# A change to a kernel

A Trainium2 kernel in raw Bass. Each change is traced through the code before it is run; then its result is given, and at the end why.

## The inputs

From the reference program:

~~~python
kernel_name = 'mk_xattn_ffn_d2_seqx_r8_b5e570'
~~~

The reference program's inputs, by name, type and shape:

~~~text
x: float32 [8, 256, 128]
ctx_768: float32 [8, 256, 96]
mask_BxS2_bk0: bool [8, 256]
L0_xattn_ln_x_g: float32 [96]
L0_xattn_ln_x_b: float32 [96]
L0_xattn_ln_l_g: float32 [128]
L0_xattn_ln_l_b: float32 [128]
L0_xattn_qn_g: float32 [64]
L0_xattn_kn_g: float32 [64]
L0_xattn_Wq: float32 [128, 128]
L0_xattn_Wkv: float32 [256, 96]
L0_xattn_Wlkv: float32 [256, 128]
L0_xattn_Wo: float32 [128, 128]
L0_xattn_bo: float32 [128]
L0_ffn_wqkv: float32 [2, 128, 1536]
L0_ffn_q_scale: float32 [2, 64]
L0_ffn_k_scale: float32 [2, 64]
L0_ffn_wo: float32 [2, 512, 128]
L0_ffn_ln_g: float32 [2, 128]
L0_ffn_ln_b: float32 [2, 128]
L0_ffn_w1: float32 [2, 128, 682]
L0_ffn_b1: float32 [2, 682]
L0_ffn_w2: float32 [2, 341, 128]
L0_ffn_b2: float32 [2, 128]
L1_xattn_Wq: float32 [128, 512]
L1_xattn_Wk: float32 [96, 512]
L1_xattn_Wv: float32 [96, 512]
L1_xattn_Wo: float32 [512, 128]
L1_xattn_bo: float32 [128]
L1_ffn_clip_x: float32 [1]
L1_ffn_clip_down: float32 [1]
L1_ffn_w_gate: float32 [352, 128]
L1_ffn_w_up: float32 [352, 128]
L1_ffn_w_down: float32 [128, 352]
~~~

## The kernel

This version passes the check below. Parts that the changes do not touch are left out, as marked.

~~~python
from contextlib import ExitStack
import numpy as np
import concourse.bass as bass
from concourse import mybir
from concourse.alu_op_type import AluOpType as ALU
ACT = mybir.ActivationFunctionType
AXX = mybir.AxisListType.X
F32 = mybir.dt.float32
BF16 = mybir.dt.bfloat16
U8 = mybir.dt.uint8
U32 = mybir.dt.uint32
P = 128
B, S, D, DC = 8, 256, 128, 96
T = B * S // P
DH = 64
# ... lines 16 to 18 left out
WINDOW = 64
HID = int(D * 4 * 2 / 3)
DEPTH = 2
IQ = 352
QMAX = 127.0
LN_PARTS = [(0, 4), (4, 8), (8, T)]
COLUMNS_A = 8
BIG = 1e28
ROUND = 1.5 * 2.0 ** 23
HCH = [(0, 128), (128, 128), (256, HID - 256)]
# ... lines 29 to 31 left out
QCH = [(0, 128), (128, 128), (256, IQ - 256)]
A_STEPS = 2
A_UNITS = B * A_STEPS
# ... lines 35 to 51 left out
    for name, at in pieces:
# ... lines 53 to 89 left out
    number("B", b_pieces(B_END, 1, step))
    number("F", f_tail(1, step))
number_groups(1)
C_STEPS = 4
C_UNITS = range(A_UNITS + DEPTH * T, A_UNITS + DEPTH * T + B * C_STEPS)
C_MID = ["W", "k01", "k23", "v1"]
# ... lines 96 to 101 stand in the diff
def c_order():
    order = [(name, 0) for name in C_FIRST] + [("t", 1)]
    for b in range(B):
        for i in range(C_STEPS):
            for name in (C_MID[i], C_END[i]):
                if c_batch(name, b) is not None:
                    order.append((name, c_batch(name, b)))
    return order + [("W", B - 1)]
number("C", c_order())
def program(nc, t_in, out):
    sems = {}
    def sem(name):
        if name not in sems:
            sems[name] = ctx.enter_context(nc.semaphore(name))
        return sems[name]
# ... lines 117 to 120 left out
    with ExitStack() as ctx:
        def sb(name, shape, dt=F32):
            return ctx.enter_context(nc.sbuf_tensor(name, shape, dt))
        PS = ctx.enter_context(nc.psum_tensor("PS", [P, 8, 512], F32))
# ... lines 125 to 127 left out
        hq = big[:].rearrange("p (c t) -> p c t", c=3)
# ... lines 129 to 144 left out
        identb = sb("identb", [P, P], BF16)
# ... lines 146 to 172 left out
        woC = sb("woC", [P, 4, D])
# ... lines 174 to 183 left out
        rtmp = sb("rtmp", [P, 12])
# ... lines 185 to 196 left out
        bstf = sb("bstf", [P, 4, 6])
        mvt = sb("mvt", [P, 4, 2])
        rt = sb("rt", [P, 4])
        zx = sb("zx", [P, 2, D])
        mvh = sb("mvh", [P, 4, 2])
        negr = sb("negr", [P, 1])
# ... lines 203 to 208 left out
        oT = sb("oT", [P, 2, 2, 4, P])
        hs = sb("hs", [P, 4, D])
        h2T = sb("h2T", [P, 2, 512])
        gel = sb("gel", [P, 3, 512])
        hh = sb("hh", [P, 3, 512])
# ... lines 214 to 216 left out
        wqb = sb("wqb", [P, 2, 3, D], BF16)
        wdb = sb("wdb", [D, IQ], BF16)
        wguT = sb("wguT", [P, 2, IQ], BF16)
        wdT = sb("wdT", [P, 3, D], BF16)
# ... lines 221 to 224 left out
        dsc = sb("dsc", [P, D])
        qt = sb("qt", [P, 2, 512])
        zqb = sb("zqb", [P, 512], BF16)
        zqT = hs[:].rearrange("p j d -> p (j d)").bitcast(BF16).rearrange("p (k t) -> p k t", k=2)
        hqb = sb("hqb", [P, 2, 3, 512], BF16)
        am = sb("am", [P, T])
        am2 = sb("am2", [P, 12])
        sc = sb("sc", [P, 16])
        clips = sb("clips", [P, 2])
        yout = rot[:, 0:2].rearrange("p k (j d) -> p k j d", j=4)
        qTB = big[:, 0:2 * 4 * P].rearrange("p (a c s) -> p a c s", a=2, c=4)
        kTB = big[:, 2 * 4 * P:2 * 4 * P + 2 * 4 * (S + WINDOW)].rearrange("p (a c s) -> p a c s", a=2, c=4)
        def psb(k):
            return PS[:, k, :].bitcast(BF16)
        def c_bank(u, par):
            return PS[:, u % 2 * 2 + par, :]
        s_full, nb_full, e_full, p_full, t_full, pT_full = ([sem("%s%d" % (name, par)) for par in range(2)]
                                                            for name in ("scores", "max", "exp", "prob", "turned", "pT"))
        bank_full, bank_free = ([sem("bank_%s%d" % (name, k)) for k in range(3)] for name in ("full", "free"))
        b_v2 = [sem("B_v2_%d" % k) for k in range(4)]
        def a_piece(name, b):
            n = PIECE["A", name, b]
            return PS[:, 5 + n % 3, :], n % 3, n // 3
        def b_piece(name, g):
            n = PIECE["B", name, g]
            return PS[:, 5 + n % 3, :], n % 3, n // 3
        def c_piece(name, f):
            n = PIECE["C", name, f]
            return PS[:, 5 + n % 3, :], n % 3, n // 3
        def f_piece(name, G):
            n = PIECE["F", name, G]
            return PS[:, 5 + n % 3, :], n % 3, n // 3
        def f_bank(G, c, k):
            return PS[:, (G % 4 * 3 + c) % 2 * 2 + k, :]
        block = ctx.enter_context(nc.Block())
        @block.sync
        def _(sp):
            def load(dst, src, name):
                sp.dma_start(dst, src).then_inc(sem(name), 16)
            def row(a):
                return a.rearrange("(o n) -> o n", o=1)
            def col(a):
                return a.rearrange("(n o) -> n o", o=1)
            def load_tokens(part):
                lo, hi = [(0, 4), (4, T)][part]
                for dst, name in ((x, "x"), (ctxs, "ctx_768")):
                    load(dst[:, lo:hi], t_in[name][lo // 2:hi // 2].rearrange("b (j p) d -> p (b j) d", p=P), "ld_tokens%d" % part)
# ... lines 272 to 283 left out
            def later_loads():
# ... lines 285 to 290 left out
                sp.wait_ge(sem("const"), N_CONST)
# ... lines 292 to 321 left out
            def shifted_values(layer, tiles):
                for t in tiles:
                    _, k, turn = b_piece("v", layer * T + t)
                    sp.wait_ge(bank_free[k], 2 * turn + 2)
                    sp.dma_start(V2[DH:P, t % 4, :], V1[0:DH, t % 4, :]).then_inc(b_v2[t % 4], 16)
                    if t % 2:
                        sp.dma_start(V2[0:DH, t % 4, :], V1[DH:P, (t - 1) % 4, :]).then_inc(b_v2[t % 4], 16)
            sp.wait_ge(sem("xeff"), 1)
            gains(1)
            shifted_values(0, range(T))
            projections(1)
            _, k, turn = b_piece("W", T - 1)
            sp.wait_ge(bank_full[k], turn + 1)
            output_weights(1)
            shifted_values(1, range(2))
# ... lines 337 to 347 stand in the diff
            for m in (ident, neghalf, identb, pick, ones):
                nc.gpsimd.memset(m[:], -0.5 if m is neghalf else 1.0 if m is ones else 0.0).then_inc(sem("const0"), 1)
            pool.wait_ge(sem("const0"), 5)
            for m in (ident, identb):
                nc.gpsimd.affine_select(out=m[:], in_=m[:], compare_op=ALU.not_equal, fill=1.0, base=0,
# ... lines 353 to 356 left out
            def rest_of_constants():
                nc.gpsimd.memset(negr[:], -ROUND).then_inc(sem("const"), 1)
                nc.gpsimd.memset(wgu[:, :, 2, :], 1.0).then_inc(sem("const"), 1)
                nc.gpsimd.memset(am2[:], 0.0).then_inc(sem("const"), 1)
# ... lines 361 to 363 left out
            def rsqrt(dst, src, tmp, lift, op, tmp_sem, nth, scale=None):
                if scale is None:
                    ts(tmp, src, lift, None, op).then_inc(sem(tmp_sem), 1)
                else:
                    ts(tmp, src, scale, lift, ALU.mult, op).then_inc(sem(tmp_sem), 1)
                wait_apart(pool,
                           (sem(tmp_sem), nth))
                return tt(dst, tmp, neghalf[:, 0, 0:tmp.shape[1]], ALU.pow)
            for name in ("y_ready", "C_z"):
                pool.sem_inc(sem(name), FIRST)
            def next_input(b):
                pool.wait_ge(sem("C_xst"), b + 1)
                tt(zx[:], x[:, b * 2:b * 2 + 2, :], mvt[:, 0:2, 0:1].broadcast_to([P, 2, D]), ALU.subtract).then_inc(sem("C_xc"), 1)
                rsqrt(rt[:, 0:2], mvt[:, 0:2, 1], rtmp[:, 0:2], 1e-5, ALU.add, "C_xtmp", b + 1).then_inc(sem("C_xr"), 1)
                pool.wait_ge(sem("C_xr"), b + 1)
                pool.wait_ge(sem("C_xc"), b + 1)
                tt(y[:, b * 2:b * 2 + 2, :], zx[:], rt[:, 0:2].unsqueeze(2).broadcast_to([P, 2, D]), ALU.mult) \
                    .then_inc(sem("C_z"), 1)
            def a_rstd(part):
                at = slice(*LN_PARTS[part])
                pool.wait_ge(sem("A_stats"), part + 1)
                ts(ltmp[:, 0, at], mv[:, at, 1], 1.0 + 1e-5, 1e-10, ALU.mult, ALU.add)
                ts(ltmp[:, 1, at], mvc[:, at, 1], 1e-5, None, ALU.add).then_inc(sem("A_ltmp"), 1)
                pool.wait_ge(sem("A_ltmp"), part + 1)
                tt(rstdA[:, :, at], ltmp[:, :, at], neghalf[:, :, at], ALU.pow).then_inc(sem("A_rstd"), 1)
# ... lines 389 to 399 left out
            def a_bias(b):
                pool.wait_ge(sem("A_hn"), b + 1)
                xb = x[:, b * 2:b * 2 + 2, :]
                tt(xb, xb, boA[:].unsqueeze(1).broadcast_to([P, 2, D]), ALU.add).then_inc(sem("A_bias"), 1)
            def a_norm(b):
                pool.wait_ge(sem("A_ss"), 3 * b + 3)
                ts(rtmp[:], ssA[:], 1.0 / DH, 1e-16, ALU.mult, ALU.max).then_inc(sem("A_tmp"), 1)
                pool.wait_ge(sem("A_tmp"), b + 1)
                tt(rsA[:], rtmp[:], neghalf[:, 0, 0:12], ALU.pow).then_inc(sem("A_rs"), 1)
                pool.wait_ge(sem("A_rs"), b + 1)
                for name in ("lat0", "lat1", "ctx"):
                    _, k, turn = a_piece(name, b)
                    pool.wait_ge(bank_free[k], 2 * turn + 2)
# ... lines 413 to 416 left out
                tt(kl, kl, rl[:, :, 2:4].unsqueeze(3).broadcast_to([P, 2, 2, DH]), ALU.mult).then_inc(sem("A_kn"), 1)
                tt(kc, kc, rc.unsqueeze(3).broadcast_to([P, 2, 2, DH]), ALU.mult).then_inc(sem("A_kn"), 1)
                ts(rq[:, b % 3], rl[:, :, 0:2], DH ** -0.5, None, ALU.mult).then_inc(sem("A_rq"), 1)
            def a_next(b):
                pool.wait_ge(sem("A_xst"), b + 1)
                ts(rtmp[:, 0:2], mvt[:, 0:2, 1], 1e-5, None, ALU.add).then_inc(sem("A_xtmp"), 1)
                pool.wait_ge(sem("A_xtmp"), b + 1)
                tt(rt[:, 0:2], rtmp[:, 0:2], neghalf[:, 0, 0:2], ALU.pow).then_inc(sem("A_xr"), 1)
# ... lines 425 to 439 left out
            nc.gpsimd.tensor_copy(bands[:], gel[:, 0:2, :]).then_inc(sem("bands"), 1)
# ... lines 441 to 450 left out
            def b_turned_k(g):
                _, k, turn = b_piece("k", g)
                pool.wait_ge(bank_free[k], 2 * turn + 2)
                r = rot[:, g % 2 * 2, :]
                tt(r, r, rsin[:, 0, :], ALU.add).then_inc(sem("B_ksum"), 1)
                pool.wait_ge(sem("B_kss"), g + 1)
                rsqrt(rsk[:], ss[:, g % 2, 0, :], btmp[:, 0, :], 1e-24, ALU.max, "B_ktmp", g + 1).then_inc(sem("B_krs"), 1)
# ... lines 458 to 460 left out
                tt(r3, r3, rsk[:].unsqueeze(2).broadcast_to([P, H, DH]), ALU.mult).then_inc(sem("B_k"), 1)
            def b_turned_q(g):
                _, k, turn = b_piece("q", g)
                pool.wait_ge(bank_free[k], 2 * turn + 2)
                r = rot[:, g % 2 * 2 + 1, :]
                tt(r, r, rsin[:, 1, :], ALU.add).then_inc(sem("B_q"), 1)
# ... lines 467 to 469 left out
            def f_copy(G):
# ... lines 471 to 474 left out
                pool.wait_ge(bank_free[k], 2 * turn + 2)
                nc.gpsimd.tensor_copy(hs[:, :, 0:DH], y[:, G % 4 * 4:G % 4 * 4 + 4, 0:DH]).then_inc(sem("F_copy"), 1)
            def f_rstd(G):
                pool.wait_ge(sem("F_hst"), G + 1)
                rsqrt(rs[:, 0:4], mvh[:, :, 1], rtmp[:, 0:4], 1e-5, ALU.add, "F_tmp", G + 1).then_inc(sem("F_rs"), 1)
# ... lines 480 to 495 left out
            def c_rstd(f):
                wait_apart(pool,
                           (sem("C_yst"), f + 1))
                rsqrt(rstd[:, 0:2], mvl[:, 0:2, 1], rtmp[:, 0:2], 1e-5, ALU.add, "C_ytmp", f + 1).then_inc(sem("C_yr"), 1)
            def c_bias(f):
                pool.wait_ge(sem("C_hn"), f + 1)
                xb = x[:, f * 2:f * 2 + 2, :]
                tt(xb, xb, boC[:].unsqueeze(1).broadcast_to([P, 2, D]), ALU.add).then_inc(sem("C_bias"), 1)
# ... lines 504 to 507 left out
            for b in range(B):
                if b:
                    next_input(b - 1)
                if b + 2 < B:
                    c_rstd(b + 2)
                    c_bias(b + 2)
# ... lines 514 to 525 stand in the diff
            def a_wait_copied(b, *names):
                for name in names:
                    _, k, turn = a_piece(name, b)
                    pe.wait_ge(bank_free[k], 2 * turn + 2)
            def a_make(name, b):
                ps, k, turn = a_piece(name, b)
                if turn:
                    pe.wait_ge(bank_free[k], 2 * turn)
                if name == "t":
                    pe.wait_ge(sem("A_hn"), b + 1)
                    pe.wait_ge(sem("A_xn"), b + 1)
                    for j in range(2):
                        tr(ps[:, j * P:(j + 1) * P], hn[:, j, :], ident[:])
# ... lines 539 to 557 left out
                else:
                    pe.wait_ge(sem("chain_o_free"), b * A_STEPS + A_STEPS)
# ... lines 560 to 562 left out
            def a_scores(u):
                b, j = u // A_STEPS, u % A_STEPS
                if u >= 2:
                    for par in range(2):
                        pe.wait_ge(pT_full[par], u - 1)
# ... lines 568 to 571 left out
                for par in range(2):
                    at = slice(par * DH, par * DH + DH)
# ... lines 574 to 581 left out
            def a_values(u):
                b = u // A_STEPS
                for par in range(2):
                    pe.wait_ge(pT_full[par], u + 1)
                if u:
                    pe.wait_ge(sem("chain_o_free"), u)
# ... lines 588 to 632 left out
                    pe.wait_ge(sem("chain_o_free"), A_UNITS + g + 1)
# ... lines 634 to 640 left out
            def b_scores(layer, t):
# ... lines 642 to 649 left out
                for c in range(4):
                    for par in range(2):
                        for a in range(2):
                            at, w = slice(par * DH, par * DH + DH), slice(a * WINDOW, a * WINDOW + WINDOW)
# ... lines 654 to 670 left out
                pe.wait_ge(sem("chain_o_free"), A_UNITS + g)
# ... lines 672 to 698 left out
            def f_up(G, c):
# ... lines 700 to 710 left out
                c0, m = HCH[c]
# ... lines 712 to 758 left out
            def c_make(name, f):
                ps, k, turn = c_piece(name, f)
                pe.wait_ge(bank_free[k], 2 * turn)
                if name == "W":
                    pe.wait_ge(sem("chain_o_free"), C_UNITS[f * C_STEPS + C_STEPS - 1] + 1)
                    for j in range(2):
                        for c in range(4):
                            i = mm(ps[:, j * D:(j + 1) * D], oT[:, f % 2, j, c, :], woC[:, c, :], start=(c == 0), stop=(c == 3))
                elif name == "t":
                    pe.wait_ge(sem("C_hn"), f + 1)
                    for j in range(2):
                        i = tr(ps[:, j * P:(j + 1) * P], hn[:, j, :], ident[:])
                elif name[0] == "v":
                    j = int(name[1])
                    i = mm(ps, ctxT[:, f, j * P:(j + 1) * P], wvC[:], start=True, stop=True)
                else:
                    if name[0] == "q":
                        _, kt, turn_t = c_piece("t", f)
                        pe.wait_ge(bank_free[kt], 2 * turn_t + 2)
                    w, src = (wqC, hT[:, 0:S]) if name[0] == "q" else (wkC, ctxT[:, f, :])
                    for n in range(2):
                        c = int(name[1]) + n
                        i = mm(ps[:, n * S:(n + 1) * S], w[:, c * P:(c + 1) * P], src, start=True, stop=True)
                i.then_inc(bank_full[k], 1)
            def c_wait_copied(f, *names):
                for name in names:
                    _, k, turn = c_piece(name, f)
                    pe.wait_ge(bank_free[k], 2 * turn + 2)
            def c_scores(u):
                b, j, g = C_UNITS.index(u) // C_STEPS, u // 2 % 2, u % 2
                if j == 0:
                    c_wait_copied(b, *(("k23", "q23") if g else ("k01", "q01")))
                for par in range(2):
                    pe.wait_ge(pT_full[par], u - 1)
                for n in range(2):
                    for par in range(2):
                        at = slice(par * DH, par * DH + DH)
# ... lines 796 to 805 left out
            def c_values(u):
                b, g = C_UNITS.index(u) // C_STEPS, u % 2
                if u % C_STEPS == 0:
                    c_wait_copied(b, "v0", "v1")
                for par in range(2):
                    pe.wait_ge(pT_full[par], u + 1)
                pe.wait_ge(sem("chain_o_free"), u)
# ... lines 813 to 828 left out
            for name, at in f_front(0, F_LAST[0]):
                b_make(name, 1, at % T)
            pe.wait_ge(sem("F_hh"), 12)
            b_scores(1, 1)
            for name, at in f_front(0, F_LAST[1]):
                b_make(name, 1, at % T)
# ... lines 835 to 840 stand in the diff
            for u in C_UNITS[:2]:
                c_scores(u)
            c_make("t", 1)
            for n, u in enumerate(C_UNITS):
                b, i = n // C_STEPS, n % C_STEPS
                c_turn(u)
                if c_batch(C_MID[i], b) is not None:
# ... lines 848 to 868 stand in the diff
                    pe.wait_ge(sem("D_zT"), g)
                for j in range(4):
                    i = tr(psb(6)[:, j * P:(j + 1) * P], zqb[:, j * P:(j + 1) * P], identb[:])
                i.then_inc(sem("D_T"), 1)
            def d_up(g):
                pe.wait_ge(sem("D_zT"), g + 1)
                for c, (c0, m) in enumerate(QCH):
                    if g >= 1:
                        pe.wait_ge(sem("D_h"), g * 3 + c - 2)
                    for k in range(2):
                        i = mm(PS[0:m, 3 * k + c, :], wguT[:, k, c0:c0 + m], zqT[:, g % 2, :], start=True, stop=True)
# ... lines 880 to 882 left out
            def d_over_partitions(k):
                pe.wait_ge(sem("D_max"), k + 1)
                mm(PS[0:1, 7, 0:P], sc[:, 8 * k:8 * k + 1], ident[:], start=True, stop=True).then_inc(sem("D_row"), 1)
                pe.wait_ge(sem("D_top"), k + 1)
                mm(PS[:, 7, P:P + 1], ones[0:1, :], sc[0:1, 8 * k + 1:8 * k + 2], start=True, stop=True).then_inc(sem("D_all"), 1)
            d_over_partitions(0)
            pe.wait_ge(sem("D_wc"), 4)
# ... lines 890 to 907 stand in the diff
            def a_take(name, b):
                ps, k, turn = a_piece(name, b)
                act.wait_ge(bank_full[k], turn + 1)
                if name == "t":
                    af(hT[:], ps[:, 0:S], ACT.Identity, scale=colA[:, 0:1], bias=colA[:, 1:2])
                    i = af(xnT[:], ps[0:DC, S:2 * S], ACT.Identity, scale=colA[0:DC, 2:3], bias=colA[0:DC, 3:4])
                elif name == "qk":
                    act.wait_ge(sem("gains"), 1)
                    af(qTA[:, b % 2, :], ps[:, 0:S], ACT.Identity, scale=colA[:, 6:7])
                    i = af(kTA[:, b % 2, S:2 * S], ps[:, S:2 * S], ACT.Copy)
                elif name == "kc":
                    i = af(kTA[:, b % 2, 0:S], ps[:, 0:S], ACT.Copy)
# ... lines 920 to 925 left out
                else:
                    j = int(name[3])
                    af(sqA[:, j, :], ps[:, 0:2 * D], ACT.Square).then_inc(sem("A_sq"), 1)
                    i = af(avl[:, b % 3, j, :], ps[:, 0:3 * D], ACT.Copy)
                i.then_inc(bank_free[k], 2)
# ... lines 931 to 935 left out
            def a_copy(u, par):
                act.wait_ge(t_full[par], u + 1)
                af(pT[:, par].rearrange("p n q -> p (n q)"), c_bank(u, par), ACT.Copy).then_inc(pT_full[par], 1)
# ... lines 939 to 969 left out
            def b_take(name, layer, t):
# ... lines 971 to 973 left out
                if name == "t":
                    af(hB[0:DH, b % 2, j * P:(j + 1) * P], ps[0:DH, 0:P], ACT.Copy)
                    af(hB[DH:D, b % 2, j * P + 1:(j + 1) * P + 1], ps[DH:D, 0:P], ACT.Copy).then_inc(bank_free[k], 2)
                elif name in ("k", "q"):
# ... lines 978 to 982 left out
                    af(sq[:, which, :], ps, ACT.Square).then_inc(sem("B_%ssq" % name), 1)
                elif name == "v":
                    af(V1[:, t % 4, :], ps, ACT.Copy).then_inc(bank_free[k], 2)
                else:
                    dst = qTB[:, t % 2, :, :] if name == "qT" else kTB[:, b % 2, :, WINDOW + j * P:WINDOW + (j + 1) * P]
                    af(dst, ps.rearrange("p (c n) -> p c n", c=4), ACT.Copy).then_inc(bank_free[k], 2)
            def b_exps(g, par):
                act.wait_ge(nb_full[par], A_UNITS + g + 1)
                for c in range(4):
                    at = slice(par * 4 + c, par * 4 + c + 1)
                    i = af(pc[:, g % 2, par, c * P:(c + 1) * P], c_bank(g, par)[:, c * P:(c + 1) * P], ACT.Exp,
                           bias=nb[:, g % 2, at], scale=rsq[:, g % 8, 2 * c + par:2 * c + par + 1], accum_out=den[:, g % 2, at])
# ... lines 995 to 1021 left out
            def f_copy(G):
# ... lines 1023 to 1026 left out
                af(h2T[:, G % 2], ps, ACT.Identity, scale=lnB[:, 0:1], bias=lnB[:, 1:2]).then_inc(bank_free[k], 2)
            def f_gelu(G, c):
                c0, m = HCH[c]
                act.wait_ge(sem("F_gate"), G * 3 + c + 1)
                af(gel[0:m, c, :], f_bank(G, c, 1)[0:m, :], ACT.Gelu, bias=b1[0:m, 1, c:c + 1]).then_inc(sem("F_gel"), 1)
# ... lines 1032 to 1048 left out
            def c_exps(u, par):
                act.wait_ge(nb_full[par], u + 1)
                for n in range(2):
                    i = af(pc[:, u % 2, par, n * S:(n + 1) * S], c_bank(u, par)[:, n * S:(n + 1) * S], ACT.Exp,
                           bias=nb[:, u % 2, par * 2 + n:par * 2 + n + 1],
                           accum_out=den[:, u % 2, par * 2 + n:par * 2 + n + 1])
                i.then_inc(e_full[par], 1)
            def c_copy(u, par):
                act.wait_ge(t_full[par], u + 1)
                af(pT[:, par].rearrange("p n q -> p (n q)"), c_bank(u, par), ACT.Copy).then_inc(pT_full[par], 1)
            def c_take(name, f):
# ... lines 1060 to 1069 left out
                i.then_inc(bank_free[k], 2)
# ... lines 1071 to 1092 left out
            for n, u in enumerate(C_UNITS):
# ... lines 1094 to 1101 left out
                if C_MID[i] != "W" and c_batch(C_MID[i], b) is not None:
                    c_take(C_MID[i], c_batch(C_MID[i], b))
                if c_batch(C_END[i], b) is not None:
                    late = C_END[i], c_batch(C_END[i], b)
                if u + 2 in C_UNITS:
                    c_exps(u + 2, 0)
            act.wait_ge(sem("ld_D"), 7 * 16)
            af(sc[:, 2:4], clips[:], ACT.Exp, scale=-1.0).then_inc(sem("D_e"), 1)
            nc.scalar.preload_act_table_set("silu_and_others")
            act.wait_ge(sem("D_scale"), 1)
            def d_copy(g):
# ... lines 1113 to 1119 stand in the diff
            d_tokens(0)
            d_copy(0)
            d_tokens(1)
            for g in range(4):
                for c, (c0, m) in enumerate(QCH):
                    act.wait_ge(sem("D_up"), g * 3 + c + 1)
                    if g >= 1:
                        act.wait_ge(sem("D_h"), g * 3 + c - 2)
                    af(gel[0:m, c, :], PS[0:m, c, :], ACT.Silu, scale=gus[0:m, c:c + 1]).then_inc(sem("D_gate"), 1)
                    if c == 0 and g < 3:
# ... lines 1130 to 1140 stand in the diff
            red = nc.vector.tensor_reduce
            def then(instruction, name, value, step=1):
                which = sem(name) if isinstance(name, str) else name
                instruction.then_inc(which, step)
                wait_apart(dve,
                           (which, value))
            def a_stats(part, lo, hi):
                for t in range(lo, hi):
                    nc.vector.bn_stats(bst[:, t, :], x[:, t, :])
                    i = nc.vector.bn_stats(bst2[:, t, :], ctxs[:, t, :])
                i.then_inc(sem("A_lnbn"), 1)
                dve.wait_ge(sem("A_lnbn"), lo // 4 + 1)
# ... lines 1153 to 1174 left out
            def a_squares(name, b):
# ... lines 1176 to 1179 left out
                red(ssA[:, 4 * n:4 * n + 4], sqA[:, n].rearrange("p (n d) -> p n d", n=4), AXX, ALU.add).then_inc(sem("A_ss"), 1)
            def a_max(u):
                b, j = u // A_STEPS, u % A_STEPS
                for par in range(2):
                    dve.wait_ge(s_full[par], u + 1)
                    red(mx[:, u % 2, par:par + 1], c_bank(u, par).unsqueeze(1), AXX, ALU.max, negate=True).then_inc(sem("A_mx"), 1)
# ... lines 1186 to 1190 left out
            def a_scale(u, par):
# ... lines 1192 to 1195 left out
                ts(pc[:, u % 2, par, :], pc[:, u % 2, par, :], r, None, ALU.mult).then_inc(p_full[par], 1)
            def a_outputs(u):
                dve.wait_ge(sem("chain_o"), u + 1)
                nc.vector.tensor_copy(oT[:, u // A_STEPS % 2, u % A_STEPS, 0, :], PS[:, 4, 0:P]).then_inc(sem("chain_o_free"), 1)
            def a_residual(b):
# ... lines 1201 to 1203 left out
                xb = x[:, b * 2:b * 2 + 2, :]
                tt(xb, ps[:, 0:2 * D].rearrange("p (j d) -> p j d", j=2), xb, ALU.add).then_inc(bank_free[k], 2)
                dve.wait_ge(bank_free[k], 2 * turn + 2)
# ... lines 1207 to 1260 left out
            def magnitudes(t0, t1):
                dve.wait_ge(sem("C_z"), t1 // 2 + FIRST)
                red(am[:, t0:t1], y[:, t0:t1, :], AXX, ALU.max, apply_absolute_value=True).then_inc(sem("C_am"), 1)
# ... lines 1264 to 1286 left out
                    ts(diag[:], ident[:], wsc[:, 6:7], None, ALU.mult).then_inc(sem("D_wq"), 1)
# ... lines 1288 to 1303 left out
            def b_max(g, par):
                dve.wait_ge(s_full[par], A_UNITS + g + 1)
                at = slice(par * 4, par * 4 + 4)
# ... lines 1307 to 1311 left out
            def b_scale(g, par):
                dve.wait_ge(e_full[par], A_UNITS + g + 1)
                at = slice(par * 4, par * 4 + 4)
# ... lines 1315 to 1321 left out
                    .then_inc(sem("chain_o_free"), 1)
# ... lines 1323 to 1387 left out
            def f_gate(G, c):
                if G % 4 + c == 0:
                    dve.wait_ge(sem("ld_w12"), G // 4 * (12 * 16) + 12 * 16)
                c0, m = HCH[c]
# ... lines 1392 to 1395 left out
            def f_residual(G):
                ps, k, turn = f_piece("d", G)
                yb = y[:, G % 4 * 4:G % 4 * 4 + 4, :]
                dve.wait_ge(bank_full[k], turn + 1)
                then(tt(yb, ps.rearrange("p (j d) -> p j d", j=4), yb, ALU.add), bank_free[k], 2 * turn + 2, 2)
                tt(yb, yb, b2[:].unsqueeze(1).broadcast_to([P, 4, D]), ALU.add).then_inc(sem("y_ready"), 2)
# ... lines 1402 to 1428 left out
            def c_sum(f):
                dve.wait_ge(sem("y_ready"), FIRST + DEPTH * B + f // 2 * 2 + 2)
                xb = x[:, f * 2:f * 2 + 2, :]
# ... lines 1432 to 1467 left out
            def c_scale(u, par):
# ... lines 1469 to 1471 left out
                dve.wait_ge(sem("C_rden"), C_UNITS.index(u) * 2 + par + 1)
                for n in range(2):
                    pn = pc[:, u % 2, par, n * S:(n + 1) * S]
                    i = ts(pn, pn, r[:, n:n + 1], None, ALU.mult)
                i.then_inc(p_full[par], 1)
            def c_outputs(u):
                b, j, g = C_UNITS.index(u) // C_STEPS, u // 2 % 2, u % 2
                dve.wait_ge(sem("chain_o"), u + 1)
                nc.vector.tensor_copy(oT[:, b % 2, j, 2 * g:2 * g + 2, :], PS[:, 4, 0:2 * P].rearrange("p (c q) -> p c q", c=2)) \
                    .then_inc(sem("chain_o_free"), 1)
            def c_residual(f):
                ps, k, turn = c_piece("W", f)
                dve.wait_ge(bank_full[k], turn + 1)
                dve.wait_ge(sem("C_bias"), f + 1)
# ... lines 1486 to 1491 stand in the diff
            for par in range(2):
                c_scale(C_UNITS[0], par)
            for par in range(2):
                c_max(C_UNITS[1], par)
            for n, u in enumerate(C_UNITS):
                b, i = n // C_STEPS, n % C_STEPS
                if u + 1 in C_UNITS:
                    for par in range(2):
                        c_scale(u + 1, par)
                if i == 0 and b:
                    c_residual(b - 1)
# ... lines 1503 to 1506 left out
                if u + 2 in C_UNITS:
                    for par in range(2):
                        c_max(u + 2, par)
                c_outputs(u)
                if b == B - 2 and i >= 1:
# ... lines 1512 to 1537 stand in the diff
                red(sc[0:1, c + 1:c + 2], PS[0:1, 7, 0:P], AXX, ALU.max).then_inc(sem("D_top"), 1)
                dve.wait_ge(sem("D_clip"), 4)
                dve.wait_ge(sem("D_all"), k + 1)
                then(stt(sc[:, c + 6:c + 7], PS[:, 7, P:P + 1], 1.0 / QMAX, sc[:, c + 5:c + 6], ALU.mult, ALU.mult),
                     "D_s", 6 + 2 * k)
# ... lines 1543 to 1552 stand in the diff
            d_quant(0)
# ... lines 1554 to 1578 stand in the diff
            def d_round(g):
# ... lines 1580 to 1605 stand in the diff
    t = np.arange(S, dtype=f)
    freqs = t[:, None] * (f(1.0) / f(10000.0) ** (half / f(DH)))[None, :]
    base = (half + f(0.4 * DH)) / f(1.4 * DH)
    scale = base[None, :] ** ((t - S // 2) / f(WINDOW // 2))[:, None]
    two = lambda a: np.concatenate([a, a], -1)
    cos, sin, scale = two(np.cos(freqs)), two(np.sin(freqs)), two(scale)
# ... lines 1612 to 1642 left out
~~~

## The check

Each version is built for the chip and then run in the instruction-level simulator with its race detector on. The run must end, and the outputs must be finite and agree with the reference within bounds. A version can fail by a data race, a semaphore race, a deadlock, NaN or inf, wrong values, a read of memory that it has not written, or a refusal by the build. The simulator fills memory that was never written with NaN and refuses most reads of bytes that still belong to an earlier tile. The race detector takes semaphore waits and drains, with what follows from them, as order. Queue order serves between TensorE's matmuls and transposes, except in the row-tile case below; on another engine it does not order a compute instruction's write after an earlier compute instruction's read, whatever the distance. It also counts as data races, when nothing orders them, two engines on one PSUM bank and 32-partition quadrant, reads included; two matmuls from different row tiles of one tiling mode into one bank and quadrant; and two Pool instructions in which different Q7 cores both read or both write the same 16 partitions, the cores being counted from each operand's start partition. A wait on an engine's compute instruction covers its earlier compute instructions. Most reads of SBUF or PSUM bytes last written under another tensor's name are refused, padding included.

## Change 1, to the kernel above

~~~diff
--- before.py
+++ after.py
@@ -96,6 +96,7 @@
 C_END = ["q01", "q23", "v0", "t"]
 C_AHEAD = {"W": -1, "t": 2}
 C_FIRST = ["q01", "q23"]
+OUT_PARTS = [(0, 2), (2, 4), (4, 6), (6, 7), (7, 8)]
 def c_batch(name, b):
     f = b + C_AHEAD.get(name, 1)
     return f if 0 <= f < B else None
@@ -337,11 +338,11 @@
             sp.wait_ge(sem("y_ready"), B + B + FIRST)
             ffn_weights(1)
             shifted_values(1, range(2, T))
-            with sp.Fori(0, 4) as g:
-                sp.wait_ge(sem("y_out"), g + 1)
-                sp.dma_start(out[bass.ds(g * 2, 2)].rearrange("b (j p) d -> p (b j) d", p=P),
-                             x[:, bass.ds(g * 4, 4), :]).then_inc(sem("stored"), 16)
-            sp.wait_ge(sem("stored"), 4 * 16)
+            for n, (blo, bhi) in enumerate(OUT_PARTS):
+                sp.wait_ge(sem("y_out"), n + 1)
+                sp.dma_start(out[blo:bhi].rearrange("b (j p) d -> p (b j) d", p=P),
+                             x[:, blo * 2:bhi * 2, :]).then_inc(sem("stored"), 16)
+            sp.wait_ge(sem("stored"), len(OUT_PARTS) * 16)
         @block.gpsimd
         def _(pool):
             tt, ts = nc.gpsimd.tensor_tensor, nc.gpsimd.tensor_scalar
@@ -514,12 +515,19 @@
             for par in range(2):
                 pool.wait_ge(s_full[par], C_UNITS[-1] + 1)
             nc.gpsimd.memset(hq[:, 2, :], 0.0).then_inc(sem("D_zero"), 1)
-            pool.wait_ge(sem("C_xst"), B)
-            rsqrt(rt[:, 0:2], mvt[:, 0:2, 1], rtmp[:, 0:2], 1e-5, ALU.add, "C_xtmp", B).then_inc(sem("C_xr"), 1)
+            for j in range(2):
+                pool.wait_ge(sem("C_last_st"), j + 1)
+                rsqrt(rt[:, 2 + j:3 + j], mvt[:, 2 + j:3 + j, 1], rtmp[:, 2 + j:3 + j], 1e-5, ALU.add, "C_xtmp", B + j) \
+                    .then_inc(sem("C_last_r"), 1)
             pool.wait_ge(sem("D_scale"), 1)
             for g in range(1, 4):
                 yb = y[:, g * 4:g * 4 + 4, :]
                 ts(yb, yb, sc[:, 7:8], QMAX, ALU.mult, ALU.min).then_inc(sem("D_q0"), 1)
+                if g >= 2:
+                    pool.wait_ge(sem("D_q0"), g + 1)
+                    pool.wait_ge(sem("D_zq"), g - 1)
+                    ts(qt[:, g % 2, :], yb.rearrange("p j d -> p (j d)"), -QMAX - 1.0, ROUND, ALU.max, ALU.add) \
+                        .then_inc(sem("D_q2"), 1)
         @block.tensor
         def _(pe):
             mm, tr = nc.tensor.matmul, nc.tensor.transpose
@@ -835,6 +843,13 @@
             for step in range(T + 1):
                 b_step(1, step)
             f_groups(1)
+            def c_last(j):
+                ps, k, turn = c_piece("W", B - 1)
+                pe.wait_ge(bank_free[k], 2 * turn)
+                pe.wait_ge(sem("chain_o_free"), C_UNITS[(B - 1) * C_STEPS + 2 * j + 1] + 1)
+                for c in range(4):
+                    i = mm(ps[:, j * D:(j + 1) * D], oT[:, (B - 1) % 2, j, c, :], woC[:, c, :], start=(c == 0), stop=(c == 3))
+                i.then_inc(sem("C_last_W"), 1)
             for name in C_FIRST:
                 c_make(name, 0)
             pe.wait_ge(sem("F_hh"), 2 * 12)
@@ -848,21 +863,25 @@
                     c_make(C_MID[i], c_batch(C_MID[i], b))
                 if u + 2 in C_UNITS:
                     c_scores(u + 2)
+                if n == len(C_UNITS) - 2:
+                    c_last(0)
+                if n == len(C_UNITS) - 1:
+                    pe.wait_ge(sem("D_wq"), 1)
+                    for par in range(2):
+                        pe.wait_ge(pT_full[par], u)
+                    for k in range(2):
+                        for c, (c0, m) in enumerate(QCH):
+                            i = tr(psb(k)[:, c0:c0 + m], wqb[0:m, k, c, :], identb[0:m, 0:m])
+                    i.then_inc(sem("D_wT"), 1)
                 c_values(u)
-                if c_batch(C_END[i], b) is not None:
+                if n < len(C_UNITS) - 1 and c_batch(C_END[i], b) is not None:
                     c_make(C_END[i], c_batch(C_END[i], b))
-            c_make("W", B - 1)
-            for par in range(2):
-                pe.wait_ge(pT_full[par], C_UNITS[-1] + 1)
-            pe.wait_ge(sem("chain_o_free"), C_UNITS[-1] + 1)
-            c_wait_copied(B - 1, "k01", "k23", "W")
-            pe.wait_ge(sem("D_wq"), 1)
-            for k in range(2):
-                for c, (c0, m) in enumerate(QCH):
-                    tr(psb(k)[:, c0:c0 + m], wqb[0:m, k, c, :], identb[0:m, 0:m])
             for c, (c0, m) in enumerate(QCH):
                 tr(psb(2)[0:m, c * P:(c + 1) * P], wdb[:, c0:c0 + m], identb[:])
             mm(PS[:, 3, 0:D], ones[:], diag[:], start=True, stop=True).then_inc(sem("D_wT"), 1)
+            c_last(1)
+            c_wait_copied(B - 1, "k01", "k23")
+            pe.wait_ge(sem("C_last_x"), 2)
             def d_turn(g):
                 pe.wait_ge(sem("D_zq"), g + 1)
                 if g:
@@ -890,18 +909,20 @@
             d_turn(0)
             for g in range(4):
                 d_up(g)
-            def d_down(g):
-                pe.wait_ge(sem("D_hq"), g + 1)
-                if g >= 1:
-                    pe.wait_ge(sem("D_yo"), g)
-                for j in range(4):
+            def d_down(n):
+                blo, bhi = OUT_PARTS[n]
+                g = blo // 2
+                pe.wait_ge(sem("D_hq"), n + 1)
+                if 1 <= n < 4:
+                    pe.wait_ge(sem("D_yo"), n)
+                for j in range(blo % 2 * 2, blo % 2 * 2 + (bhi - blo) * 2):
                     for c, (c0, m) in enumerate(QCH):
                         i = mm(PS[:, 7, j * P:(j + 1) * P], hqb[0:m, g % 2, c, j * P:(j + 1) * P], wdT[0:m, c, :],
                                start=(c == 0), stop=(c == 2))
                 i.then_inc(sem("D_down"), 1)
             d_over_partitions(1)
-            for g in range(4):
-                d_down(g)
+            for n in range(len(OUT_PARTS)):
+                d_down(n)
         @block.scalar
         def _(act):
             af = nc.scalar.activation
@@ -1113,7 +1134,10 @@
                 act.wait_ge(sem("D_T"), g + 1)
                 af(zqT[:, g % 2, :], psb(6)[:, 0:512], ACT.Copy).then_inc(sem("D_zT"), 1)
             def d_tokens(g):
-                act.wait_ge(sem("D_q1"), g + 1)
+                if g < 2:
+                    act.wait_ge(sem("D_q1"), g + 1)
+                else:
+                    act.wait_ge(sem("D_q2"), g - 1)
                 if g >= 1:
                     act.wait_ge(sem("D_T"), g)
                 af(zqb[:], qt[:, g % 2, :], ACT.Identity, bias=negr[:, 0:1]).then_inc(sem("D_zq"), 1)
@@ -1130,11 +1154,13 @@
                         d_copy(g + 1)
                     if c == 1 and g < 2:
                         d_tokens(g + 2)
-            for g in range(4):
+            for n, (blo, bhi) in enumerate(OUT_PARTS):
+                g = blo // 2
                 act.wait_ge(sem("D_hr"), g + 1)
                 if g >= 2:
                     act.wait_ge(sem("D_down"), g - 1)
-                af(hqb[:, g % 2], (hh, gel)[g % 2][:], ACT.Identity, bias=negr[:, 0:1]).then_inc(sem("D_hq"), 1)
+                at = slice(blo % 2 * S, blo % 2 * S + (bhi - blo) * S)
+                af(hqb[:, g % 2, :, at], (hh, gel)[g % 2][:, :, at], ACT.Identity, bias=negr[:, 0:1]).then_inc(sem("D_hq"), 1)
         @block.vector
         def _(dve):
             tt, ts, stt = nc.vector.tensor_tensor, nc.vector.tensor_scalar, nc.vector.scalar_tensor_tensor
@@ -1486,6 +1512,22 @@
                 xb = x[:, f * 2:f * 2 + 2, :]
                 then(tt(xb, ps[:, 0:2 * D].rearrange("p (j d) -> p j d", j=2), xb, ALU.add), bank_free[k], 2 * turn + 2, 2)
                 new_tokens("C", f + 1, f * 2)
+            def c_last(j):
+                ps, k, turn = c_piece("W", B - 1)
+                t = T - 2 + j
+                dve.wait_ge(sem("C_last_W"), j + 1)
+                dve.wait_ge(sem("C_bias"), B)
+                tt(x[:, t, :], ps[:, j * D:(j + 1) * D], x[:, t, :], ALU.add).then_inc(sem("C_last_x"), 1)
+                dve.wait_ge(sem("C_last_x"), j + 1)
+                nc.vector.bn_stats(bstf[:, 2 + j, :], x[:, t, :]).then_inc(sem("C_last_bn"), 1)
+                dve.wait_ge(sem("C_last_bn"), j + 1)
+                nc.vector.bn_aggr(mvt[:, 2 + j, :], bstf[:, 2 + j, :]).then_inc(sem("C_last_st"), 1)
+            def c_last_tokens(j):
+                t = T - 2 + j
+                dve.wait_ge(sem("C_last_r"), j + 1)
+                ts(y[:, t, :], x[:, t, :], mvt[:, 2 + j, 0:1], rt[:, 2 + j:3 + j], ALU.subtract, ALU.mult).then_inc(sem("C_last_y"), 1)
+                dve.wait_ge(sem("C_last_y"), j + 1)
+                red(am[:, t:t + 1], y[:, t:t + 1, :], AXX, ALU.max, apply_absolute_value=True).then_inc(sem("C_am"), 1)
             for par in range(2):
                 c_max(C_UNITS[0], par)
             c_norm(1)
@@ -1512,26 +1554,27 @@
                     quantise_weights(i - 1)
                 if b == B - 1 and i < 2:
                     quantise_weights(i + 3)
-                if b == B - 1 and i >= 1:
+                if b == B - 1 and i in (1, 2):
                     magnitudes((i - 1) * 4, i * 4)
-            c_residual(B - 1)
+                if b == B - 1 and i == 2:
+                    magnitudes(8, T - 2)
+                    c_last(0)
+            c_last_tokens(0)
+            for k in range(2):
+                dve.wait_ge(sem("D_wT"), 1)
+                nc.vector.tensor_copy(wguT[:, k, :], psb(k)[:, 0:IQ]).then_inc(sem("D_wc"), 1)
+            c_last(1)
             dve.wait_ge(sem("D_e"), 1)
             for k in range(2):
                 ts(sc[:, 8 * k + 4:8 * k + 5], sc[:, 2 + k:3 + k], 1.0, None, ALU.add).then_inc(sem("D_clip"), 1)
             dve.wait_ge(sem("D_clip"), 2)
             for k in range(2):
                 nc.vector.reciprocal(sc[:, 8 * k + 5:8 * k + 6], sc[:, 8 * k + 4:8 * k + 5]).then_inc(sem("D_clip"), 1)
-            dve.wait_ge(sem("D_wT"), 1)
-            for k in range(2):
-                nc.vector.tensor_copy(wguT[:, k, :], psb(k)[:, 0:IQ]).then_inc(sem("D_wc"), 1)
+            dve.wait_ge(sem("D_wT"), 2)
             nc.vector.tensor_copy(wdT[:, 0:2, :], psb(2)[:, 0:2 * P].rearrange("p (c d) -> p c d", c=2))
             nc.vector.tensor_copy(wdT[0:IQ - 256, 2, :], psb(2)[0:IQ - 256, 2 * P:3 * P]).then_inc(sem("D_wc"), 1)
             nc.vector.tensor_copy(dsc[:], PS[:, 3, 0:D]).then_inc(sem("D_wc"), 1)
-            dve.wait_ge(sem("C_xr"), B)
-            for j in range(2):
-                i = ts(y[:, T - 2 + j, :], x[:, T - 2 + j, :], mvt[:, j, 0:1], rt[:, j:j + 1], ALU.subtract, ALU.mult)
-            i.then_inc(sem("C_z"), 1)
-            magnitudes(T - 4, T)
+            c_last_tokens(1)
             def scale_of(k):
                 c = 8 * k
                 dve.wait_ge(sem("D_row"), k + 1)
@@ -1543,10 +1586,8 @@
                 then(nc.vector.reciprocal(sc[:, c + 7:c + 8], sc[:, c + 6:c + 7]), "D_s", 7 + 2 * k)
             def d_quant(g):
                 dve.wait_ge(sem("D_q0"), g + 1)
-                if g >= 2:
-                    dve.wait_ge(sem("D_zq"), g - 1)
                 ts(qt[:, g % 2, :], y[:, g * 4:g * 4 + 4, :].rearrange("p j d -> p (j d)"), -QMAX - 1.0, ROUND, ALU.max, ALU.add)                     .then_inc(sem("D_q1"), 1)
-            dve.wait_ge(sem("C_am"), 4)
+            dve.wait_ge(sem("C_am"), 5)
             red(sc[:, 0:1], am[:], AXX, ALU.max).then_inc(sem("D_max"), 1)
             scale_of(0)
             ts(y[:, 0:4, :], y[:, 0:4, :], sc[:, 7:8], QMAX, ALU.mult, ALU.min).then_inc(sem("D_q0"), 1)
@@ -1554,25 +1595,25 @@
             ts(gus[:, 0:6], wsc[:, 0:6], sc[:, 6:7], None, ALU.mult).then_inc(sem("D_scale"), 1)
             dve.wait_ge(sem("D_scale"), 1)
             def d_gate(g):
-                def largest(c):
-                    dve.wait_ge(sem("D_h"), g * 3 + c + 1)
-                    m = QCH[c][1]
-                    red(am2[0:m, g * 3 + c:g * 3 + c + 1], hq[0:m, c, g * 512:(g + 1) * 512], AXX, ALU.max,
+                def largest(n, c0, c1):
+                    dve.wait_ge(sem("D_h"), n * 3 + c1)
+                    red(am2[:, n * 3 + c0:n * 3 + c1], hq[:, c0:c1, n * 512:(n + 1) * 512], AXX, ALU.max,
                         apply_absolute_value=True).then_inc(sem("D_am"), 1)
                 for c, (c0, m) in enumerate(QCH):
                     dve.wait_ge(sem("D_gate"), g * 3 + c + 1)
                     stt(hq[0:m, c, g * 512:(g + 1) * 512], PS[0:m, 3 + c, :], gus[0:m, 3 + c:4 + c], gel[0:m, c, :],
                         ALU.mult, ALU.mult).then_inc(sem("D_h"), 1)
-                    if c:
-                        largest(c - 1)
-                    elif g < 2:
-                        d_quant(g + 2)
-                largest(2)
+                    if c == 0 and g:
+                        largest(g - 1, 0, 3)
+                    elif c and g == 3:
+                        largest(g, c - 1, c)
+                if g == 3:
+                    largest(g, 2, 3)
             dve.wait_ge(sem("D_zero"), 1)
             d_quant(1)
             for g in range(4):
                 d_gate(g)
-            dve.wait_ge(sem("D_am"), 12)
+            dve.wait_ge(sem("D_am"), 6)
             red(sc[:, 8:9], am2[:], AXX, ALU.max).then_inc(sem("D_max"), 1)
             scale_of(1)
             ts(dsc[:], dsc[:], sc[:, 14:15], None, ALU.mult).then_inc(sem("D_s"), 1)
@@ -1580,26 +1621,24 @@
                 r = (hh, gel)[g % 2]
                 if g >= 2:
                     dve.wait_ge(sem("D_hq"), g - 1)
-                for c in range(3):
-                    ts(r[:, c, :], hq[:, c, g * 512:(g + 1) * 512], sc[:, 15:16], QMAX, ALU.mult, ALU.min) \
-                        .then_inc(sem("D_h1"), 1)
-                for c in range(3):
-                    dve.wait_ge(sem("D_h1"), g * 3 + c + 1)
-                    i = ts(r[:, c, :], r[:, c, :], -QMAX - 1.0, ROUND, ALU.max, ALU.add)
-                i.then_inc(sem("D_hr"), 1)
-            def d_out(g):
+                ts(r[:], hq[:, :, g * 512:(g + 1) * 512], sc[:, 15:16], QMAX, ALU.mult, ALU.min).then_inc(sem("D_h1"), 1)
+                dve.wait_ge(sem("D_h1"), g + 1)
+                ts(r[:], r[:], -QMAX - 1.0, ROUND, ALU.max, ALU.add).then_inc(sem("D_hr"), 1)
+            def d_out(n):
+                blo, bhi = OUT_PARTS[n]
+                lo, hi, g = blo % 2 * 2, blo % 2 * 2 + (bhi - blo) * 2, blo // 2
                 dve.wait_ge(sem("D_s"), 10)
-                dve.wait_ge(sem("D_down"), g + 1)
-                tt(yout[:, g % 2], PS[:, 7, :].rearrange("p (j d) -> p j d", j=4),
-                   dsc[:].unsqueeze(1).broadcast_to([P, 4, D]), ALU.mult).then_inc(sem("D_yo"), 1)
-                dve.wait_ge(sem("D_yo"), g + 1)
-                xb = x[:, g * 4:g * 4 + 4, :]
-                tt(xb, yout[:, g % 2], xb, ALU.add).then_inc(sem("y_out"), 1)
+                dve.wait_ge(sem("D_down"), n + 1)
+                tt(yout[:, g % 2, lo:hi], PS[:, 7, lo * P:hi * P].rearrange("p (j d) -> p j d", j=hi - lo),
+                   dsc[:].unsqueeze(1).broadcast_to([P, hi - lo, D]), ALU.mult).then_inc(sem("D_yo"), 1)
+                dve.wait_ge(sem("D_yo"), n + 1)
+                xb = x[:, blo * 2:bhi * 2, :]
+                tt(xb, yout[:, g % 2, lo:hi], xb, ALU.add).then_inc(sem("y_out"), 1)
             d_round(0)
-            for g in range(4):
-                if g < 3:
-                    d_round(g + 1)
-                d_out(g)
+            for n in range(len(OUT_PARTS)):
+                if n < 3:
+                    d_round(n + 1)
+                d_out(n)
 def xpos_tables():
     f = np.float32
     half = np.arange(0, DH, 2, dtype=f)
~~~

### Trace

1. The hunks, in order.
   - `OUT_PARTS` is new: five parts of batches, (0,2), (2,4), (4,6), (6,7), (7,8).
   - SP: five stores of `x`, on `y_out` and `stored`.
   - Pool: the tail rsqrt is split per tile (`rt`, `rtmp`, `mvt` columns 2 and 3; `C_last_st`, `C_last_r`, `C_xtmp`). Pool also writes `qt` for g = 2, 3 (`D_q2`).
   - PE: `c_last(j)` (W bank, `C_last_W`), early weight transposes into banks 0 and 1 (`D_wT` now reaches 2), and `d_down(n)` in five parts into bank 7.
   - ACT: `d_tokens` waits `D_q2` for g >= 2; `hqb` is written in five parts.
   - DVE: `c_last`, `c_last_tokens`, new `magnitudes` splits, earlier `wguT` copies, fewer and larger `largest` reductions, merged `d_round`, and `d_out(n)` in five parts.

2. Stores. `sp.wait_ge(sem("y_out"), n + 1)` pairs with one `y_out` increment per `d_out(n)`, five in all. `x[:, blo * 2:bhi * 2, :]` gives tiles 0:4, 4:8, 8:12, 12:14, 14:16. The final wait, 5*16 = 80, is the full total, so sharing `stored` among DMAs in flight does no harm: no partial value is used. Closed.

3. Pool's tail: do the `C_xtmp` counts fit? `next_input(b - 1)` runs for b = 1..7, giving seven increments. For j = 0 the count becomes 8 and the wait is B = 8; for j = 1 it becomes 9 and the wait is B+1 = 9. `mvt[:, 2 + j]` is written by DVE `bn_aggr(...).then_inc(sem("C_last_st"), 1)` and waited for. Closed. Earlier readers of `rt` columns 2 and 3, if any, are not printed.

4. PE `c_last(0)`, at n = 30. It waits `chain_o_free` for unit index 28+1 = 29, whose `c_outputs` is DVE's trip 29. `c_values` of trip 30 needs the same count, so no cycle arises. The bank wait `2 * turn` is for the previous user of that bank. The piece order ends k23, v0, v1, W6, W7, so that user is v0. The `oT` slices for j = 0 come from units 28 and 29.
   Could `c_last(1)` write the bank while DVE still reads the j = 0 half? DVE trip 30 runs `c_outputs(u)`, then `c_last(0)`; trip 31 runs `c_outputs`. PE `c_last(1)` waits for unit 31's `chain_o_free`, and that covers DVE's earlier read. Its `start` clears bits, not data, as the Trainium skill's PSUM page states. Closed.

5. Early transposes at n = 31. `C_UNITS` starts at 16 + 2*16 = 48, so n = 31 is u = 79, with `c_bank` 2 and 3, and n = 30 is u = 78, with banks 0 and 1. The wait `pT_full[par]` >= 79 means that unit 78's copies out of banks 0 and 1 are done. No later scores go there, since u + 2 = 80 is outside `C_UNITS` at trip 30. `D_wq` comes from DVE: `quantise_weights(4)` at trip 29. PE reaches its wait at trip 31, and DVE trip 30 needs only PE work issued earlier, so no deadlock.
   The writes to banks 2 and 3 come after `c_values(79)`, which waits `pT_full` >= 80. DVE copies banks 0 and 1 at `D_wT` >= 1 and banks 2 and 3 at `D_wT` >= 2. Closed.

6. Release of the piece banks before the D phase. The old wait on W7's `bank_free` became `C_last_x` >= 2. That increment follows DVE's `c_residual(6)`, so it covers W6 and W7; v1's bank was waited for by `c_values`. Closed.

7. Magnitudes and `C_am`. Trip 29 does 0:4, trip 30 does 4:8 and 8:14, and `c_last_tokens` does tiles 14 and 15: five increments, matching `wait_ge(sem("C_am"), 5)`. `magnitudes(8, 14)` needs `C_z` 7 + FIRST, which is exactly the seven `next_input` calls. `next_input(6)` needs `C_xst` 7 from the trip 28 residual. Closed.

8. `qt` on Pool. At g = 2 it waits `D_q0` >= 3: DVE's one increment plus Pool's for g = 1 and 2. DVE's precedes `D_scale`, for which Pool waited. `D_zq` >= 1 frees `qt[0]`; g = 3 uses `D_zq` >= 2 for `qt[1]`. ACT waits `D_q2` >= 1 and then 2. Closed.

9. `largest`. For g = 1, 2, 3 at c = 0 it reduces group g-1 over [P, 3, 512] after `D_h` >= (g-1)*3 + 3; group 3 is done in three pieces. The total is 6, matching `D_am` 6. It now reads rows 96..127 of chunk 2, which Pool's `memset(hq[:, 2, :], 0.0)` wrote under the same tensor and for which `D_zero` is waited. Closed.

10. `d_round`. `D_h1` is one per group and is waited as g + 1. For g = 2, `D_hq` >= 1 frees `hh`; for g = 3, `D_hq` >= 2 frees `gel`. ACT's n = 3 and n = 4 both wait `D_hr` >= 4 and `D_down` >= 2, which frees `hqb[1]` from `d_down(1)`. The two halves are columns 0:256 and 256:512, so ACT's n = 4 write does not meet PE's n = 3 read. Closed.

11. `yout`. n = 2 rewrites `yout[0]`, which the second instruction of `d_out(0)` read. The wait `D_down` >= 3 follows PE's `D_yo` >= 2, an increment later on DVE than that read. For n = 3, `D_down` >= 4 follows `D_yo` >= 3, likewise. Closed.

12. Bank 7 in `d_down`, part by part. The output is `PS[:, 7, j * P:(j + 1) * P]` for all parts.
   - n = 0: j = 0..3. Bank 7's earlier reads by `scale_of(1)` come before `d_round(0)`, hence before `D_hq` 1.
   - n = 1, 2, 3: `if 1 <= n < 4: pe.wait_ge(sem("D_yo"), n)`. Part n's matmuls follow DVE's read of part n-1. n = 3 writes columns 0:256.
   - n = 4: j = 2, 3, columns 256:512. The condition is false, so the only wait is `D_hq` >= 5.

   Does `D_hq` >= 5 imply `D_yo` >= 4? ACT's n = 4 instruction waits `D_hr` >= 4 and `D_down` >= 2. `D_hr` 4 comes from `d_round(3)`, issued in DVE's trip n = 2 before `d_out(2)`. So `D_hq` 5 depends on nothing in `d_out(3)`.
   DVE's `d_out(3)` waits `D_down` >= 4, the increment of PE's part 3, then reads `PS[:, 7, 0:256]` on all 128 partitions. PE issues part 4 directly behind part 3 and writes bank 7 on all 128 partitions. No semaphore stands between that read and those writes in either direction.

13. Do the disjoint columns save it? The Trainium skill's PSUM page says that TensorE writing and VectorE reading one bank and 32-partition quadrant collide even at disjoint columns. The check likewise counts two engines on one bank and quadrant as a data race. The bytes themselves do not overlap, so the values alone would be right; the fault is the bank conflict.

14. Weighing. The handoffs of steps 2 to 11 close on the printed lines, so no deadlock or unwritten read is found before the end. The one fault is `d_down(4)` against the read in `d_out(3)` on bank 7. It is unordered on every schedule, and close in time too, since part 4's matmuls follow the very increment that releases the read. The forecast is a data race by PSUM bank conflict.

Verdict before the run: it fails with a data race (chance of passing: 4 in 100).

### Result

The version failed with a data race.

~~~text
PsumBankConflict: PSUM bank conflict (core 0): DVE READ(PS) and the earlier PE WRITE(PS) both use PSUM bank 7, partitions 0-31, and nothing orders them: the earlier instruction is PE instruction #3398 and engine DVE is only synchronized with PE instructions through #3392.
Prior Instruction I-6335 :  PE Matmult out=[dt.float32@PS_set+3968:[[4096, 128], [1, 128]]] in=[dt.bfloat16@wdT_set+256:[[384, 96], [1, 128]], dt.bfloat16@hqb_set+2944:[[3072, 96], [1, 128]]] start_tensor_calc=False stop_tensor_calc=True tile_size=(128, 128) tile_position=(0, 0)  update:S[D_down]++1
Current Instruction I-10874 : DVE TensorTensor wait:S[D_down]>=4 out=[dt.float32@rot_set+512:[[2048, 128], [1, 256]]] in=[dt.float32@PS_set+3584:[[4096, 128], [1, 256]], dt.float32@dsc_set:[[128, 128], [0, 2], [1, 128]]] op=AluOpType.mult  update:S[D_yo]++1
~~~

## Trying a fix

Step 12 found this. PE #3398, offset 3968 = 7*512 + 384, is the last matmul of `d_down(4)`; DVE I-10874, from 3584 with `D_down` >= 4, is the read in `d_out(3)`. Synchronization ends at #3392, part 3's end, six matmuls earlier. Part 4 needs `D_yo` >= 4.

~~~diff
--- before.py
+++ after.py
@@ -914,5 +914,5 @@
                 g = blo // 2
                 pe.wait_ge(sem("D_hq"), n + 1)
-                if 1 <= n < 4:
+                if n >= 1:
                     pe.wait_ge(sem("D_yo"), n)
                 for j in range(blo % 2 * 2, blo % 2 * 2 + (bhi - blo) * 2):
~~~

Part 4's matmuls now follow the fourth `D_yo` increment, made by the bank 7 read of `d_out(3)`. That read needs only `D_down` >= 4 from part 3, so no cycle arises; `d_out(4)` then waits for the fifth `D_down`. No count or total changes. The run had already reached the last parts, so little is left to hide a second fault: the final output values and the left-out lines are the remaining risk. Chance of passing: 95 in 100.

The patched version passed the check.

The patched version passed, so the wait for `D_yo` >= 4 closes the pair and adds no deadlock; it was not run on a chip. It cures the fault: part 4's matmuls now follow the bank read they conflicted with. It gives up their overlap with that read in `d_out(3)`. The five-part split stays. A different free bank for part 4, used in both `d_down` and `d_out`, would be another place to mend.

## Why change 1 failed

The rule that decides the case is the check's: two engines on one PSUM bank and 32-partition quadrant, with nothing ordering them, are a data race, reads included. Before the change, one `d_down` per group carried `if g >= 1: pe.wait_ge(sem("D_yo"), g)`, which protected every reuse of the bank. A chip would be harmed if the accesses overlap (not run): the Trainium skill's PSUM page reports `PSUM_COLLISION` and wrong reads even at disjoint columns.

The trace in hindsight. The forecast was right. Steps 12 and 13 decided it, and they hold: the guard is false at n = 4, and the bank and quadrant rule makes disjoint columns no defence. Step 14 says too much where it has steps 2 to 11 close on the printed lines. At least three closings lean on left-out lines: step 3 on there being no earlier readers of `rt` columns 2 and 3, step 5 on where `D_wq` is incremented inside `quantise_weights`, step 7 on `new_tokens` raising `C_xst`. The patched version keeps the lines of all three and passed, so no fault that the check sees was hidden there.

To carry over. When a loop is split into more parts that share one PSUM bank and quadrant, check that every later part's write is still ordered after the previous part's read by the other engine: disjoint columns of one bank and quadrant do not separate TensorE from VectorE.
